# A change to a kernel

A Trainium2 kernel in raw Bass for eight cores. Each change is traced through the code before it is run; then its result is given, and at the end why.

## The inputs

From the reference program:

~~~python
kernel_name = 'mk_seq_postln_d1_jaxref_1024_42c891'
def setup_inputs(seed: int = 0):
    np.random.seed(seed)
    _w = jnp.asarray
    def _L0_attn_setup():
        import jax, jax.numpy as jnp
        import numpy as np
        D_MODEL = 1024
        NUM_HEADS = 16
        HEAD_DIM = D_MODEL // NUM_HEADS
        B, L = (2, 2048)
        key = jax.random.key(seed)
        k1, k2, k3 = jax.random.split(key, 3)
        x = jax.random.normal(k1, (B, L, D_MODEL), dtype=jnp.float32)
        w_qkv = jax.random.normal(k2, (D_MODEL, 3 * D_MODEL), dtype=jnp.float32) / np.sqrt(D_MODEL)
        w_out = jax.random.normal(k3, (D_MODEL, D_MODEL), dtype=jnp.float32) / np.sqrt(D_MODEL)
        return {'x': x, 'w_qkv': w_qkv, 'w_out': w_out}
    _L0_attn_in = _L0_attn_setup()
    def _L0_ffn_setup():
        import jax, jax.numpy as jnp
        import numpy as np
        EPS = 1e-08
        def _ternary_linear(x, w):
            alpha = jnp.mean(jnp.abs(w))
            w_t = jnp.sign(w) * (jnp.abs(w) > 0.5 * alpha).astype(w.dtype)
            w_q = w + jax.lax.stop_gradient(w_t - w)
            d = x.shape[-1]
            rms = jnp.sqrt(jnp.sum(x * x, axis=-1, keepdims=True)) / jnp.sqrt(jnp.asarray(d, x.dtype))
            x_norm = x / (rms + EPS)
            return jnp.einsum('bsd,fd->bsf', x_norm, w_q)
        key = jax.random.key(seed)
        k1, k2, k3 = jax.random.split(key, 3)
        d_model, d_ff = (1024, 4096)
        B, S = (4, 4096)
        x = jax.random.normal(k1, (B, S, d_model), dtype=jnp.float32)
        w_up = jax.random.normal(k2, (d_ff, d_model), dtype=jnp.float32) * 0.02
        w_down = jax.random.normal(k3, (d_model, d_ff), dtype=jnp.float32) * 0.02
        return {'x': x, 'w_up': w_up, 'w_down': w_down}
    _L0_ffn_in = _L0_ffn_setup()
    _d = {
        "L0_attn_x": _L0_attn_in["x"],
        "L0_attn_w_qkv": _L0_attn_in["w_qkv"],
        "L0_attn_w_out": _L0_attn_in["w_out"],
        "L0_ffn_w_up": _L0_ffn_in["w_up"],
        "L0_ffn_w_down": _L0_ffn_in["w_down"],
    }
    _x0 = _d["L0_attn_x"]
    _d["L0_attn_x"] = jax.random.normal(jax.random.fold_in(jax.random.key(seed), 1), (8, 4096, 1024), dtype=_x0.dtype)
    del _x0
    return _d
~~~

## The kernel

This version passes the check below. Parts that the changes do not touch are left out, as marked.

~~~python
from collections import deque
from contextlib import ExitStack
import ml_dtypes
import numpy as np
import concourse.bass as bass
import concourse.mybir as mybir
from concourse.bass_utils import run_bass_kernel_spmd
F32 = mybir.dt.float32
BF16 = mybir.dt.bfloat16
FP8 = mybir.dt.float8e4
AF = mybir.ActivationFunctionType
ALU = mybir.AluOpType
AX = mybir.AxisListType
S = 4096
D = 1024
H = 16
FF = 4096
NP = 8
NCH = 8
NT = 32
NFB = 32
G1 = 4
G2 = NP - G1
EPS_LN = 1e-5
EPS_RMS = 1e-8
KV_SLOT = {0: 0, 1: 1, 2: 2, 3: 3, 5: 0, 6: 1, 7: 2, 4: 3}
W_ORDER = [0, 1, 2, 4, 3, 5, 6, 7]
PARKED = 4
SECOND = [5, 6, 7, 4]
NQS = 6
NPB = 5
BATCH = 1
LAG = 2
MM512, MM256, MM128 = 216.0, 112.0, 58.0
QKV_NS = 16 * MM512 + 32 * MM128
class Filler:
    def __init__(self):
        self.gens = deque()
        self.credit = 0.0
        self.done = 0.0
        self.total = 0.0
        self.later = []
    def add(self, *gens):
        self.gens.extend(gens)
    def left(self):
        return max(self.total - self.done, 0.0)
    def defer(self, pieces, fn):
        self.later.append([pieces, fn])
    def tick(self):
        for item in self.later:
            item[0] -= 1
        due = [fn for left, fn in self.later if left <= 0]
        self.later = [item for item in self.later if item[0] > 0]
        for fn in due:
            fn()
    def step(self):
        while self.gens:
            try:
                cost = next(self.gens[0])
                self.done += cost
                self.tick()
                return cost
            except StopIteration:
                self.gens.popleft()
        return None
    def pull(self, ns):
        self.credit += ns
        while self.credit > 0:
            cost = self.step()
            if cost is None:
                self.credit = 0.0
                return
            self.credit -= cost
    def finish(self):
        while self.step() is not None:
            pass
        while self.later:
            self.tick()
        self.credit = 0.0
def woven(main, every, *small):
    small = deque(small)
    for n, cost in enumerate(main):
        yield cost
        if n % every == every - 1 and small:
            yield from small.popleft()
    for gen in small:
        yield from gen
def blocks(c, js):
    rows = [(j, max(0, j - 4 * c), 0) for j in js]
    if len(js) == 2:
        rows[1] = (js[1], 3, -384)
    return rows
def bound_end(p, c):
    if p == W_ORDER[0] or (p == W_ORDER[-1] and c < 2):
        return c
    return c | 1
class Plan:
    def __init__(self):
        self.rows = []
        self.units = []
        self.fill = {}
        self.turns = [0, 0]
        self.idle = deque([0, 1])
        self.prior = {}
        self.build()
    def put(self, *row):
        self.rows.append(row)
    def take(self, *key):
        k = self.idle.popleft()
        self.turns[k] += 1
        self.fill[key] = (k, self.turns[k])
    def give(self, *key):
        self.idle.append(self.fill[key][0])
    def nth(self, *kinds):
        out = {}
        for row in self.rows:
            if row[0] in kinds:
                out[row[1:]] = len(out) + 1
        return out
    def att_units(self, pairs, c):
        units = [(j,) for j in range(4 * c + 1)]
        units += [(4 * c + 1, 4 * c + 3), (4 * c + 2,)]
        return [(p, c, js) for p in pairs for js in units]
    def build(self):
        put, take, give = self.put, self.take, self.give
        work = Filler()
        pend = deque()
        unmasked = deque()
        seen = set()
        normed_last = [None]
        slot_end, pair_end = {}, {}
        pvs = [0]
        def load_w(n, *parts):
            for part in parts:
                put("load_w", W_ORDER[n], part)
        load_w(0, 1)
        put("load_x", 0, 0)
        put("load_x", 0, 1)
        load_w(0, 0, 2)
        load_w(1, 1, 0, 2)
        for c in range(1, NCH):
            for half in range(2):
                put("load_x", c, half)
        def gemm(part, p, c):
            take(part, p, c)
            for i in range(4):
                put("gemm", part, p, c, i)
                if i < 3:
                    yield 2 * MM512
        def qkv(p, c):
            n = W_ORDER.index(p)
            self.prior["slot", p, c] = slot_end.get(KV_SLOT[p])
            yield from gemm("k", p, c)
            self.prior["sq", "k", p, c] = normed_last[0]
            put("k_out", p, c)
            if p == PARKED:
                put("park_k", c)
            give("k", p, c)
            yield 2 * MM512
            yield from gemm("q", p, c)
            self.prior["sq", "q", p, c] = normed_last[0]
            self.prior["qt", p, c] = pair_end.get(p - 2)
            put("q_out", p, c)
            give("q", p, c)
            work.defer(7, lambda: norm(p, c))
            yield 2 * MM512
            take("v", p, c)
            for t4 in range(4):
                put("v_mm", p, c, t4)
                if t4 < 3:
                    yield 8 * MM128
            if c == NCH - 1 and n + 2 < NP:
                load_w(n + 2, 1, 0, 2)
            put("v_out", p, c)
            if p == PARKED:
                put("park_v", c)
            give("v", p, c)
            yield 8 * MM128
            if p == W_ORDER[-1]:
                free_x(c)
        def norm(p, c):
            take("norm", p, c)
            put("norm", p, c)
            give("norm", p, c)
            normed_last[0] = (p, c)
            if bound_end(p, c) == c:
                work.defer(4, lambda: bound(p, c))
        def bound(p, c):
            take("bound", p, c)
            put("bound", p, c)
            give("bound", p, c)
            seen.update(("bias", p, b) for b in range(NCH)
                        if bound_end(p, b) == c)
        def emit_sc(p, c, js):
            u = len(self.units)
            self.units.append((p, c, js))
            put("sc", u)
            pend.append(u)
            if js[0] >= 4 * c:
                unmasked.append(u)
        def masks(before):
            while unmasked and unmasked[0] < before:
                put("mask", unmasked.popleft())
        def emit_pv():
            u = pend.popleft()
            masks(u + 1)
            p, c, js = self.units[u]
            put("pv", u)
            pvs[0] += 1
            if js[-1] == 4 * c + 2 and c == NCH - 1:
                slot_end[KV_SLOT[p]] = pair_end[p] = pvs[0]
            if js[-1] == 4 * c + 2:
                put("att_out", p, c)
                outs[c] += 1
                load_att()
        outs, next_att = [0] * NCH, [0, 0]
        def load_att():
            c = next_att[0]
            if c < NCH and outs[c] == NP and next_att[1] == c:
                put("load_att", c)
                next_att[0] += 1
        def drain(lag, more):
            while pend and len(pend) > lag + more * (
                    self.units[pend[0]][2][0] == 0):
                emit_pv()
        def fetch(n):
            if n < 128:
                put("wt_load", n)
        def weights():
            for n in range(3):
                fetch(n)
            yield 0.0
            for n in range(64):
                for h in range(2):
                    put("wt_abs", n, h)
                    if h == 1:
                        fetch(n + 3)
                    yield 680.0
            take("thr")
            put("thr")
            give("thr")
            yield 800.0
            for t in range(64):
                for h in range(2):
                    put("wt_neg", t, h)
                    yield 400.0
                    put("wt_ter", t, h)
                    if h == 0:
                        yield 720.0
                put("wt_store", t)
                fetch(t + 67)
                yield 720.0
        side = weights()
        side_credit = [0.0]
        def side_pull(ns):
            side_credit[0] += ns
            while side_credit[0] > 0.0:
                cost = next(side, None)
                if cost is None:
                    return
                side_credit[0] -= cost
        def free_x(c):
            if c < 2:
                put("load_wo", c)
                return
            for _ in side:
                pass
            if c == 2:
                for i in range(4):
                    put("load_xr", i)
            if c < 4:
                put("load_up", 2 * c - 4, c)
                put("load_up", 2 * c - 3, c)
            else:
                put("load_dn", c - 4)
        entries = [(c, p) for c in range(NCH) for p in SECOND]
        def load_q(m):
            if m < len(entries):
                put("load_q", m, *entries[m], len(self.units) if m >= NQS else 0)
        full = sum(4 * c + 2.5 for c in range(NCH))
        order = [(p, c) for c in range(NCH) for p in W_ORDER[:2]]
        order += [(p, c) for p in W_ORDER[2:] for c in range(NCH)]
        side_pace = 64 * 3600.0 / (G1 * full * 0.92 - 45.0)
        work.add(*[qkv(*x) for x in order])
        work.total = len(order) * QKV_NS
        to_do = G1 * full + 2.5 * G2
        first = [(p, c, self.att_units([p], c)) for p in range(G1)
                 for c in range(NCH)]
        for p, c, units in first:
            while ("bias", p, c) not in seen:
                work.step()
            if p == G1 - 1 and c == NCH - 1:
                while ("q_out", 7, 1) not in self.rows:
                    work.step()
                for m in range(4, NQS):
                    load_q(m)
                units = self.att_units(SECOND, 0) + units
            elif p == G1 - 1 and c == NCH - 2:
                while ("bias", 7, 0) not in seen:
                    work.step()
                put("unpark", 0)
                for m in range(4):
                    load_q(m)
            for n in range(0, len(units), BATCH):
                batch = units[n:n + BATCH]
                wide = 0.0
                for unit in batch:
                    emit_sc(*unit)
                    last = unit[2] == (4 * unit[1] + 2,)
                    wide += 0.5 if last else 1.0
                    if last and unit[0] >= G1:
                        load_q(SECOND.index(unit[0]) + NQS)
                masks(len(self.units) - len(batch))
                rate = work.left() / max(to_do, 1.0)
                if p == 0 and c < 5:
                    rate = max(rate, 2 * QKV_NS / (4 * c + 2.5))
                to_do -= wide
                work.pull(rate * wide)
                if p > 0 or c >= 4:
                    side_pull(side_pace * wide)
                drain(LAG, 3 - BATCH)
        work.finish()
        while pend:
            emit_pv()
        put("unpark", 1)
        put("unpark", 2)
        def att_trans(c):
            def tile(tt):
                take("trans", c, tt)
                put("trans", c, tt)
                if tt == 3:
                    next_att[1] += 1
                    load_att()
                put("trans_out", c, tt)
                give("trans", c, tt)
                yield 8 * MM128
            return [tile(tt) for tt in range(4)]
        def proj(i):
            for h in range(2):
                take("proj", i, h)
                for half in range(2):
                    put("proj", i, h, half)
                    if half == 0:
                        yield 4 * MM512
                put("proj_out", i, h)
                give("proj", i, h)
                yield 4 * MM512
            put("ln1", i)
            def normed():
                put("normed", i)
                seen.add(("xn", i))
            work.defer(6, normed)
        def xn_trans(i):
            while ("xn", i) not in seen:
                work.tick()
            take("xn_trans", i)
            put("xn_trans", i)
            give("xn_trans", i)
            yield 8 * MM128
        def up(s):
            for g in range(16):
                take("up", s, g)
                put("up", s, g)
                give("up", s, g)
                if g == 0:
                    while pend:
                        emit_pv()
                n = 8 * s + g // 2 + 4
                if g % 2 == 1 and n < 128:
                    put("load_up", n, None)
        def sums(s):
            take("sums", s)
            put("sums", s)
            give("sums", s)
            yield 60.0
        def down(i):
            for h in range(2):
                take("down", i, h)
                for f in range(8):
                    put("down", i, h, f)
                    if f < 7:
                        yield 4 * MM512
                put("down_out", i, h)
                give("down", i, h)
                yield 4 * MM512
            put("ln2", i)
            def normed():
                put("final", i)
                if i + 4 < NT:
                    put("load_xr", i + 4)
            work.defer(4, normed)
        todo = deque(u for c in range(1, NCH)
                     for u in self.att_units(SECOND, c))
        filler = [0.0, 0.0] + [
            32 * MM512 + 16 * MM128 + (s % 2 == 0) * 32 * MM128
            + (s > 2) * (60 + 128 * MM512) for s in range(2, 16)]
        share = len(todo) / sum(filler)
        owed = 0.0
        for s in range(2, 19):
            gens, late = [], []
            half = s - 2
            prev = s - 3
            trans = []
            if s % 2 == 0 and 0 <= half < 16:
                trans = att_trans(half // 2)
            if 0 <= prev < 16:
                gens.append(woven(down(2 * prev), 3, sums(prev), *trans))
            else:
                gens += trans
            if 0 <= half < 16:
                gens += [proj(2 * half), proj(2 * half + 1)]
                trans = [xn_trans(2 * half), xn_trans(2 * half + 1)]
            else:
                trans = []
            if 0 <= prev < 16:
                gens.append(woven(down(2 * prev + 1), 5, *trans))
            else:
                late = trans
            work.add(*gens)
            if s < 16:
                owed += share * filler[s]
                count = 2 * round(owed / 2) if s < 15 else len(todo)
                owed -= count
                units = [todo.popleft() for _ in range(count)]
                pace = filler[s] / len(units)
                if s == 2:
                    pace *= 2.0
                for n in range(0, len(units), 2):
                    for p, c, js in units[n:n + 2]:
                        emit_sc(p, c, js)
                        if js == (4 * c + 2,):
                            load_q(4 * c + SECOND.index(p) + NQS)
                    work.pull(pace * len(units[n:n + 2]))
                    drain(LAG, 1)
                work.add(*late)
            work.finish()
            if 0 <= half < 16:
                up(half)
class Waits:
    def __init__(self, engine):
        self.engine = engine
        self.met = {}
    def wait_ge(self, sem, value):
        if value > self.met.get(sem.name, 0):
            self.met[sem.name] = value
            self.engine.wait_ge(sem, value)
def turn(sems, n):
    return sems[n % len(sems)], 16 * (n // len(sems) + 1)
def build_program():
    nc = bass.Bass("TRN2", target_bir_lowering=False)
    x_h = nc.dram_tensor("x", [S, D], F32, kind="ExternalInput")
    xt_h = nc.dram_tensor("xt", [NCH, 128, 8 * 512], F32, kind="ExternalInput")
    wqkv_h = nc.dram_tensor("w_qkv", [NP, 3, 128, 1024], F32,
                            kind="ExternalInput")
    wout_h = nc.dram_tensor("w_out", [D, D], F32, kind="ExternalInput")
    wup_h = nc.dram_tensor("w_up", [NFB, 128, 1024], F32, kind="ExternalInput")
    wdn_h = nc.dram_tensor("w_down", [NFB, 128, 1024], F32,
                           kind="ExternalInput")
    out_h = nc.dram_tensor("out", [S, D], F32, kind="ExternalOutput")
    att_h = nc.dram_tensor("att_s", [S, D], BF16)
    q_h = nc.dram_tensor("q_s", [G2, 128, S], BF16)
    k_h = nc.dram_tensor("k_s", [128, S], BF16)
    v_h = nc.dram_tensor("v_s", [128, NT * 130], BF16)
    wup8_h = nc.dram_tensor("wup8_s", [128, NFB * 1024], FP8)
    wdn8_h = nc.dram_tensor("wdn8_s", [128, NFB * 1024], FP8)
# ... lines 466 to 474 left out
    pw_h = nc.inline_tensor(np.tile(np.array([[0.5, -0.5, -1.0]],
                                             np.float32), (128, 1)), "pw")
    ctx = ExitStack()
    def sb(stack, name, shape, dtype):
        return stack.enter_context(nc.sbuf_tensor(name, shape, dtype))
# ... lines 480 to 484 left out
    def power(k, n):
        return bass.AP(pw, k, [[3, 128], [0, n]])
# ... lines 487 to 494 left out
    pb = sb(ctx, "pb", [128, NPB, 2, 512], BF16)
    qs = sb(ctx, "qs", [128, NQS, 512], BF16)
    ast = sb(ctx, "ast", [128, 2, 4, 128], BF16)
    park = ExitStack()
# ... lines 499 to 502 left out
    one = ExitStack()
    xT = sb(one, "xT", [128, NCH, 8, 512], BF16)
    qt = sb(one, "qt", [128, 2, S], BF16)
    wq = sb(one, "wq", [128, 2, 3, 8, 128], BF16)
# ... lines 507 to 530 left out
    def keys(p, c, j, h):
        if p == PARKED and c == 0:
            return k0[64 * h:64 * h + 64, 128 * j:128 * j + 128]
        return kt[64 * h:64 * h + 64, KV_SLOT[p], 128 * j:128 * j + 128]
    def values(p, c, j, h):
        if p == PARKED and c == 0:
            return v0[:, j, 65 * h:65 * h + 65]
        return vs[:, KV_SLOT[p], j, 65 * h:65 * h + 65]
    sc = [ctx.enter_context(nc.psum_tensor(f"sc{i}", [128, 2, 512], F32))
          for i in range(2)]
    pv = ctx.enter_context(nc.psum_tensor("pv", [128, 2, 512], F32))
    mm = [ctx.enter_context(nc.psum_tensor(f"mm{i}", [128, 512], F32))
          for i in range(2)]
    mmb = [m.bitcast(BF16) for m in mm]
    def sem(name):
        return ctx.enter_context(nc.semaphore(name))
    def sem_ring(name, n):
        return [sem(f"{name}{i}") for i in range(n)]
# ... lines 549 to 563 left out
    const_in = sem("const_in")
    x_in = sem_ring("x_in", 16)
    wq_in = sem_ring("wq_in", 6)
    q_out = sem_ring("q_out", 2)
    ast_out = sem_ring("ast_out", 2)
    wr_in = sem_ring("wr_in", 3)
    ter_out = sem_ring("ter_out", 2)
    qs_in = sem_ring("qs_in", NQS)
    kpk_out, vpk_out = sem_ring("kpk_out", 2), sem_ring("vpk_out", 2)
    k_in, v_in = sem_ring("k_in", 3), sem_ring("v_in", 3)
# ... lines 574 to 576 left out
    up_in = sem_ring("up_in", 4)
    xr_in = sem_ring("xr_in", 4)
    y_out = sem_ring("y_out", 4)
    plan = Plan()
    rows, units, fill, prior = plan.rows, plan.units, plan.fill, plan.prior
    PART = {"q": 0, "k": 1, "v": 2}
    n_w = {key: n - 1 for key, n in plan.nth("load_w").items()}
    n_qst = {key: n - 1 for key, n in plan.nth("q_out").items()
             if key[0] >= G1}
    n_qst = {key: i for i, key in enumerate(n_qst)}
    n_att = plan.nth("att_out")
    n_bias = plan.nth("bound")
    bias_order = list(n_bias)
    n_kx = {}
    for row in rows:
        if row[0] == "norm" and row[2] > 0:
            n_kx[row[1:]] = len(n_kx) + 1
    n_sq = {}
    for row in rows:
        if row[0] in ("k_out", "q_out"):
            n_sq[row[0][0], row[1], row[2]] = len(n_sq) + 1
    pv_at = {units[row[1]]: n + 1 for n, row in
             enumerate(r for r in rows if r[0] == "pv")}
    mask_at, exp_at = {}, {}
    for row in rows:
        if row[0] == "mask":
            mask_at[row[1]] = len(mask_at) + 1
    def att_end(p):
        return pv_at[p, NCH - 1, (4 * NCH - 2,)]
    def unparked(sems, c, j):
        return sems[0 if c == 0 else 1 if j < 8 else 2], 16
    with ctx, two, nc.Block("main") as block:
        @block.tensor
        def _(e):
            w = Waits(e)
            atts = 0
            for row in rows:
                kind = row[0]
                if kind == "gemm":
                    part, p, c, i = row[1:]
                    k, n = fill[part, p, c]
                    if i == 0:
                        w.wait_ge(*turn(wq_in, n_w[p, PART[part]]))
                        w.wait_ge(emptied[k], n - 1)
                    wt = wq[:, W_ORDER.index(p) % 2]
                    for ch in (2 * i, 2 * i + 1):
                        w.wait_ge(*turn(x_in, 2 * c + ch // 4))
                        ins = e.matmul(mm[k][:], wt[:, PART[part], ch, :],
                                       xT[:, c, ch, :], start=(ch == 0),
                                       stop=(ch == 7))
                    if i == 3:
                        ins.then_inc(filled[k], 1)
                elif kind == "v_mm":
                    p, c, t4 = row[1:]
                    k, n = fill["v", p, c]
                    if t4 == 0:
                        w.wait_ge(*turn(wq_in, n_w[p, 2]))
                        w.wait_ge(emptied[k], n - 1)
                    wt = wq[:, W_ORDER.index(p) % 2]
                    for ch in range(8):
                        ins = e.matmul(mm[k][:, 128 * t4:128 * t4 + 128],
                                       xT[:, c, ch, 128 * t4:128 * t4 + 128],
                                       wt[:, 2, ch, :], start=(ch == 0),
                                       stop=(ch == 7))
                    if t4 == 3:
                        ins.then_inc(filled[k], 1)
                elif kind == "norm":
                    p, c = row[1:]
                    k, n = fill["norm", p, c]
                    w.wait_ge(const_in, 80)
                    w.wait_ge(sq_done, n_sq["q", p, c])
                    w.wait_ge(emptied[k], n - 1)
                    for v in range(8):
                        ins = e.matmul(
                            mm[k][:, 2 * v:2 * v + 2],
                            sqb[:, v // 4,
                                128 * (v % 4):128 * (v % 4) + 128],
                            bass.AP(blk, 0, [[128, 128], [64, 2]]),
                            start=True, stop=True)
                    ins.then_inc(filled[k], 1)
                elif kind == "bound":
                    p, c = row[1:]
                    k, n = fill["bound", p, c]
                    col = p * NCH + c
                    kn, nn = fill["norm", p, c]
                    w.wait_ge(emptied[kn], nn)
                    if c > 0:
                        w.wait_ge(kx_done, n_kx[p, c])
                    w.wait_ge(emptied[k], n - 1)
                    for v in range(4):
                        ins = e.matmul(
                            mm[k][:, 128 * v:128 * v + 128],
                            bass.AP(kqx, 4 * col + v,
                                    [[256, 128], [0, 128]]),
                            idn[:], start=True, stop=True)
                    ins.then_inc(filled[k], 1)
                elif kind == "thr":
                    k, n = fill["thr",]
                    w.wait_ge(const_in, 80)
                    w.wait_ge(thr_done, 1)
                    w.wait_ge(emptied[k], n - 1)
                    e.matmul(mm[k][:, 0:2], onef[:], thr[:, 0:2], start=True,
                             stop=True).then_inc(filled[k], 1)
                elif kind == "sc":
                    u = row[1]
                    p, c, js = units[u]
                    if p < G1:
                        q = qt[:, p % 2, 512 * c:512 * c + 512]
                        k, n = fill["q", p, c]
                        w.wait_ge(emptied[k], n)
                    else:
                        m = 4 * c + SECOND.index(p)
                        q = qs[:, m % NQS]
                        w.wait_ge(*turn(qs_in, m))
                    if p == PARKED:
                        w.wait_ge(*unparked(k_in, c, js[-1]))
                    else:
                        k, n = fill["k", p, js[-1] // 4]
                        w.wait_ge(emptied[k], n)
                    w.wait_ge(exp_done, u - 1)
                    for j, r, shift in blocks(c, js):
                        for h in range(2):
                            ins = e.matmul(
                                sc[u % 2][:, h, 128 * r + shift:512 + shift],
                                keys(p, c, j, h),
                                q[64 * h:64 * h + 64, 128 * r:512], start=True,
                                stop=True, tile_position=(64 * h, 0))
                    ins.then_inc(sc_done, 1)
                elif kind == "pv":
                    u = row[1]
                    p, c, js = units[u]
                    if u in mask_at:
                        w.wait_ge(masked, mask_at[u])
                    else:
                        w.wait_ge(exp_done, u + 1)
                    if p == PARKED:
                        w.wait_ge(*unparked(v_in, c, js[-1]))
                    else:
                        k, n = fill["v", p, js[-1] // 4]
                        w.wait_ge(emptied[k], n)
                    if js[0] == 0:
                        w.wait_ge(att_done, atts)
                    tail = [4 * c, 4 * c + 1, 4 * c + 2, 4 * c + 2]
                    for j, r, shift in blocks(c, js):
                        for h in range(2):
                            for s in range(r, 4):
                                ins = e.matmul(
                                    pv[:, h, 66 * s:66 * s + 65],
                                    pb[:, u % NPB, h, 128 * s + shift:
                                       128 * s + shift + 128],
                                    values(p, c, j, h),
                                    start=(j == 0 and s == 0),
                                    stop=(j == tail[s]), skip_group_check=True)
                    ins.then_inc(pv_done, 1)
                elif kind == "att_out":
                    atts += 1
                elif kind == "trans":
# ... lines 734 to 736 left out
                    w.wait_ge(att_in, 16 * (c + 1))
                    for ch in range(8):
                        ins = e.transpose(mmb[k][:, 128 * ch:128 * ch + 128],
                                          atto[:, tt, 128 * ch:128 * ch + 128],
                                          idn[:])
                    ins.then_inc(filled[k], 1)
                elif kind == "proj":
                    i, h, half = row[1:]
                    k, n = fill["proj", i, h]
                    if half == 0:
                        w.wait_ge(emptied[k], n - 1)
                        ka, na = fill["trans", i // 4, i % 4]
                        w.wait_ge(emptied[ka], na)
                        for c in range(2):
                            w.wait_ge(wo_in[c], 16)
                    for ch in range(4 * half, 4 * half + 4):
                        ins = e.matmul(
                            mm[k][:],
                            aT[:, ch, 128 * (i % 4):128 * (i % 4) + 128],
                            wo[:, ch, 512 * h:512 * h + 512], start=(ch == 0),
                            stop=(ch == 7))
                    if half == 1:
                        ins.then_inc(filled[k], 1)
                elif kind == "xn_trans":
                    i = row[1]
                    k, n = fill["xn_trans", i]
                    w.wait_ge(emptied[k], n - 1)
                    w.wait_ge(xn_done, i + 1)
                    for ch in range(8):
                        ins = e.transpose(mmb[k][:, 128 * ch:128 * ch + 128],
                                          xn[:, i % 2, 128 * ch:128 * ch + 128],
                                          idn[:])
                    ins.then_inc(filled[k], 1)
                elif kind == "up":
                    s, g = row[1:]
# ... lines 772 to 777 left out
                    for b in range(2):
                        for ch in range(8):
                            ins = e.matmul(mm[k][:, 256 * b:256 * b + 256],
                                           wup8[:, (2 * g + b) % 16, ch, :],
                                           xnT[:, ch, :], start=(ch == 0),
                                           stop=(ch == 7))
                    ins.then_inc(filled[k], 1)
                elif kind == "sums":
                    s = row[1]
# ... lines 787 to 789 left out
                    for t in range(2):
                        ins = e.matmul(mm[k][:, t:t + 1],
                                       acc[:, 128 * t:128 * t + 128],
                                       onef[:, 0:1], start=True, stop=True)
                    ins.then_inc(filled[k], 1)
                elif kind == "down":
                    i, h, f = row[1:]
# ... lines 797 to 799 left out
                    for fb in range(4 * f, 4 * f + 4):
                        kg, ng = fill["up", i // 2, fb // 2]
                        w.wait_ge(emptied[kg], ng)
                        w.wait_ge(dn_in[fb // 8], 16)
                        ins = e.matmul(
                            mm[k][:],
                            hT[:, fb, 128 * (i % 2):128 * (i % 2) + 128],
                            wdn8[:, fb, 512 * h:512 * h + 512],
                            start=(fb == 0), stop=(fb == NFB - 1))
                    if f == 7:
                        ins.then_inc(filled[k], 1)
        @block.vector
        def _(e):
# ... lines 813 to 817 left out
            e.memset(bass.AP(vpk, 64, [[2 * 4 * 130, 128], [65, 2 * 4 * 2]]),
                     1.0).then_inc(ones_set, 1)
            for row in rows:
                kind = row[0]
                if kind == "k_out":
# ... lines 823 to 830 left out
                    else:
                        if prior["slot", p, c] is not None:
                            w.wait_ge(pv_done, prior["slot", p, c])
                        dst = kt[:, KV_SLOT[p], 512 * c:512 * c + 512]
                    e.tensor_copy(dst, mm[k][:]).then_inc(emptied[k], 1)
                elif kind == "q_out":
                    p, c = row[1:]
                    k, n = fill["q", p, c]
                    w.wait_ge(filled[k], n)
                    if p < G1:
                        if prior["qt", p, c] is not None:
                            w.wait_ge(pv_done, prior["qt", p, c])
                        dst = qt[:, p % 2, 512 * c:512 * c + 512]
                    else:
                        i = n_qst[p, c]
                        if i >= 2:
                            w.wait_ge(*turn(q_out, i - 2))
                            old = [x for x in n_qst if n_qst[x] == i - 2][0]
                            w.wait_ge(sq_done, n_sq["q", old[0], old[1]])
                        dst = qst[:, i % 2]
                    e.tensor_copy(dst, mm[k][:]).then_inc(emptied[k], 1)
                elif kind == "v_out":
                    p, c = row[1:]
# ... lines 854 to 1017 left out
                elif kind == "normed":
# ... lines 1019 to 1026 left out
                    else:
                        for a in (1, 2):
                            w.wait_ge(*turn(q_out, len(n_qst) - a))
                        w.wait_ge(sq_done, len(n_sq))
                        k, n = fill["norm", W_ORDER[-1], NCH - 1]
                        w.wait_ge(filled[k], n)
# ... lines 1033 to 1107 left out
        def _(e):
            w = Waits(e)
            for row in rows:
                kind = row[0]
                if kind == "sc":
# ... lines 1113 to 1118 left out
                    if u >= NPB:
                        w.wait_ge(pv_done, pv_at[units[u - NPB]])
                    e.activation(pb[:, u % NPB, :, off:512],
                                 sc[u % 2][:, :, off:512], AF.Exp,
                                 bias=bias[:, col:col + 1], scale=0.125
                                 ).then_inc(exp_done, 1)
                elif kind == "up":
# ... lines 1126 to 1131 left out
                    e.activation(
                        hT[:, 2 * g:2 * g + 2, :].rearrange("p a n -> p (a n)"),
                        mm[k][:], AF.Gelu).then_inc(emptied[k], 1)
        @block.gpsimd
        def _(e):
            w = Waits(e)
            links = 0
            for row in rows:
                kind = row[0]
                if kind == "load_w":
# ... lines 1142 to 1146 left out
                    e.dma_start(
                        wq[:, n % 2, part],
                        wqkv_h[p, part].rearrange("p (c n) -> p c n", n=128)
                    ).then_inc(turn(wq_in, n_w[p, part])[0], 16)
                elif kind == "load_x":
                    c, half = row[1:]
                    e.dma_start(
                        xT[:, c, 4 * half:4 * half + 4],
                        xt_h[c, :, 2048 * half:2048 * half + 2048]
                        .rearrange("p (c n) -> p c n", n=512)
                    ).then_inc(x_in[2 * c + half], 16)
                elif kind in ("k_out", "q_out"):
                    p, c = row[1:]
# ... lines 1160 to 1244 left out
        def _(e):
# ... lines 1246 to 1249 left out
            for row in rows:
                kind = row[0]
                if kind == "q_out":
                    p, c = row[1:]
                    if p >= G1:
# ... lines 1255 to 1257 left out
                        e.dma_start(q_h[p - G1, :, 512 * c:512 * c + 512],
                                    qst[:, i % 2]
                                    ).then_inc(turn(q_out, i)[0], 16)
                elif kind == "att_out":
                    p, c = row[1:]
# ... lines 1263 to 1298 left out
                elif kind == "unpark":
# ... lines 1300 to 1306 left out
                    else:
                        w.wait_ge(pv_done, att_end(G1 - 1))
                        kd = kt[:, KV_SLOT[PARKED], 128 * a:128 * b]
                        vd = vs[:, KV_SLOT[PARKED], a:b]
# ... lines 1311 to 1314 left out
                elif kind == "load_q":
                    m, c, p, done = row[1:]
                    w.wait_ge(*turn(q_out, n_qst[p, c]))
                    if done > 0:
                        w.wait_ge(sc_done, done)
# ... lines 1320 to 1382 left out
_NC_CACHE = {}
def kernel(L0_attn_x, L0_attn_w_qkv, L0_attn_w_out, L0_ffn_w_up,
# ... lines 1385 to 1390 left out
    B = x.shape[0]
# ... lines 1392 to 1411 left out
~~~

## The check

Each version is built for the chip and then run in the instruction-level simulator with its race detector on. The run must end, and the outputs must be finite and agree with the reference within bounds. A version can fail by a data race, a semaphore race, a deadlock, NaN or inf, wrong values, a read of memory that it has not written, or a refusal by the build. The simulator fills memory that was never written with NaN and refuses most reads of bytes that still belong to an earlier tile. The race detector takes semaphore waits and drains, with what follows from them, as order. Queue order serves between TensorE's matmuls and transposes, except in the row-tile case below; on another engine it does not order a compute instruction's write after an earlier compute instruction's read, whatever the distance. It also counts as data races, when nothing orders them, two engines on one PSUM bank and 32-partition quadrant, reads included; two matmuls from different row tiles of one tiling mode into one bank and quadrant; and two Pool instructions in which different Q7 cores both read or both write the same 16 partitions, the cores being counted from each operand's start partition. A wait on an engine's compute instruction covers its earlier compute instructions. Most reads of SBUF or PSUM bytes last written under another tensor's name are refused, padding included.

## Change 1, to the kernel above

~~~diff
--- before.py
+++ after.py
@@ -29,7 +29,7 @@
 SECOND = [5, 6, 7, 4]
 NQS = 6
 NPB = 5
-BATCH = 1
+BATCH = 2
 LAG = 2
 MM512, MM256, MM128 = 216.0, 112.0, 58.0
 QKV_NS = 16 * MM512 + 32 * MM128
@@ -143,10 +143,10 @@
                 put("load_x", c, half)
         def gemm(part, p, c):
             take(part, p, c)
-            for i in range(4):
+            for i in range(8):
                 put("gemm", part, p, c, i)
-                if i < 3:
-                    yield 2 * MM512
+                if i < 7:
+                    yield MM512
         def qkv(p, c):
             n = W_ORDER.index(p)
             self.prior["slot", p, c] = slot_end.get(KV_SLOT[p])
@@ -156,26 +156,26 @@
             if p == PARKED:
                 put("park_k", c)
             give("k", p, c)
-            yield 2 * MM512
+            yield MM512
             yield from gemm("q", p, c)
             self.prior["sq", "q", p, c] = normed_last[0]
             self.prior["qt", p, c] = pair_end.get(p - 2)
             put("q_out", p, c)
             give("q", p, c)
-            work.defer(7, lambda: norm(p, c))
-            yield 2 * MM512
+            work.defer(14, lambda: norm(p, c))
+            yield MM512
             take("v", p, c)
-            for t4 in range(4):
-                put("v_mm", p, c, t4)
-                if t4 < 3:
-                    yield 8 * MM128
+            for i in range(8):
+                put("v_mm", p, c, i)
+                if i < 7:
+                    yield 4 * MM128
             if c == NCH - 1 and n + 2 < NP:
                 load_w(n + 2, 1, 0, 2)
             put("v_out", p, c)
             if p == PARKED:
                 put("park_v", c)
             give("v", p, c)
-            yield 8 * MM128
+            yield 4 * MM128
             if p == W_ORDER[-1]:
                 free_x(c)
         def norm(p, c):
@@ -184,7 +184,7 @@
             give("norm", p, c)
             normed_last[0] = (p, c)
             if bound_end(p, c) == c:
-                work.defer(4, lambda: bound(p, c))
+                work.defer(8, lambda: bound(p, c))
         def bound(p, c):
             take("bound", p, c)
             put("bound", p, c)
@@ -284,41 +284,46 @@
         work.add(*[qkv(*x) for x in order])
         work.total = len(order) * QKV_NS
         to_do = G1 * full + 2.5 * G2
-        first = [(p, c, self.att_units([p], c)) for p in range(G1)
-                 for c in range(NCH)]
-        for p, c, units in first:
+        first = [unit for p in range(G1) for c in range(NCH)
+                 for unit in (self.att_units(SECOND, 0)
+                              if (p, c) == (G1 - 1, NCH - 1) else [])
+                 + self.att_units([p], c)]
+        def ready(p, c):
             while ("bias", p, c) not in seen:
                 work.step()
-            if p == G1 - 1 and c == NCH - 1:
+            if p == SECOND[0] and ("q_out", 7, 1) not in self.rows:
                 while ("q_out", 7, 1) not in self.rows:
                     work.step()
                 for m in range(4, NQS):
                     load_q(m)
-                units = self.att_units(SECOND, 0) + units
-            elif p == G1 - 1 and c == NCH - 2:
+            elif (p, c) == (G1 - 1, NCH - 2) and (
+                    "unpark", 0) not in self.rows:
                 while ("bias", 7, 0) not in seen:
                     work.step()
                 put("unpark", 0)
                 for m in range(4):
                     load_q(m)
-            for n in range(0, len(units), BATCH):
-                batch = units[n:n + BATCH]
-                wide = 0.0
-                for unit in batch:
-                    emit_sc(*unit)
-                    last = unit[2] == (4 * unit[1] + 2,)
-                    wide += 0.5 if last else 1.0
-                    if last and unit[0] >= G1:
-                        load_q(SECOND.index(unit[0]) + NQS)
-                masks(len(self.units) - len(batch))
-                rate = work.left() / max(to_do, 1.0)
-                if p == 0 and c < 5:
-                    rate = max(rate, 2 * QKV_NS / (4 * c + 2.5))
-                to_do -= wide
-                work.pull(rate * wide)
-                if p > 0 or c >= 4:
-                    side_pull(side_pace * wide)
-                drain(LAG, 3 - BATCH)
+        for n in range(0, len(first), BATCH):
+            batch = first[n:n + BATCH]
+            for p, c, js in batch:
+                ready(p, c)
+            wide = 0.0
+            for unit in batch:
+                emit_sc(*unit)
+                last = unit[2] == (4 * unit[1] + 2,)
+                wide += 0.5 if last else 1.0
+                if last and unit[0] >= G1:
+                    load_q(SECOND.index(unit[0]) + NQS)
+            masks(len(self.units) - len(batch))
+            p, c = batch[0][:2]
+            rate = work.left() / max(to_do, 1.0)
+            if p == 0 and c < 5:
+                rate = max(rate, 2 * QKV_NS / (4 * c + 2.5))
+            to_do -= wide
+            work.pull(rate * wide)
+            if p > 0 or c >= 4:
+                side_pull(side_pace * wide)
+            drain(LAG, 3 - BATCH)
         work.finish()
         while pend:
             emit_pv()
@@ -619,26 +624,26 @@
                         w.wait_ge(*turn(wq_in, n_w[p, PART[part]]))
                         w.wait_ge(emptied[k], n - 1)
                     wt = wq[:, W_ORDER.index(p) % 2]
-                    for ch in (2 * i, 2 * i + 1):
-                        w.wait_ge(*turn(x_in, 2 * c + ch // 4))
-                        ins = e.matmul(mm[k][:], wt[:, PART[part], ch, :],
-                                       xT[:, c, ch, :], start=(ch == 0),
-                                       stop=(ch == 7))
-                    if i == 3:
+                    w.wait_ge(*turn(x_in, 2 * c + i // 4))
+                    ins = e.matmul(mm[k][:], wt[:, PART[part], i, :],
+                                   xT[:, c, i, :], start=(i == 0),
+                                   stop=(i == 7))
+                    if i == 7:
                         ins.then_inc(filled[k], 1)
                 elif kind == "v_mm":
-                    p, c, t4 = row[1:]
+                    p, c, i = row[1:]
+                    t4, half = divmod(i, 2)
                     k, n = fill["v", p, c]
-                    if t4 == 0:
+                    if i == 0:
                         w.wait_ge(*turn(wq_in, n_w[p, 2]))
                         w.wait_ge(emptied[k], n - 1)
                     wt = wq[:, W_ORDER.index(p) % 2]
-                    for ch in range(8):
+                    for ch in range(4 * half, 4 * half + 4):
                         ins = e.matmul(mm[k][:, 128 * t4:128 * t4 + 128],
                                        xT[:, c, ch, 128 * t4:128 * t4 + 128],
                                        wt[:, 2, ch, :], start=(ch == 0),
                                        stop=(ch == 7))
-                    if t4 == 3:
+                    if i == 7:
                         ins.then_inc(filled[k], 1)
                 elif kind == "norm":
                     p, c = row[1:]
~~~

### Trace

1. Hunks in order.
 - `BATCH = 2`: score units go out in twos, and `drain(LAG, 3 - BATCH)` becomes `drain(2, 1)`. This touches the `pb` ring (5), the `sc` ring (2) and the order of rows.
 - `gemm`: eight pieces of one `ch` each, in banks `mm[k]`.
 - `qkv`: the v part has eight pieces of four matmuls; the norm deferral goes from 7 to 14 ticks, the bound deferral from 4 to 8.
 - Main loop: one flat list `first`. A function `ready(p, c)` replaces the per-chunk preamble, with new guards on the `unpark` and `load_q` rows. This touches `qs` and `qs_in`.
 - TensorE: `gemm` and `v_mm` bodies are cut to the finer pieces, and `filled` is raised at `i == 7`.

2. `gemm` pieces. For i = 0..7 each does one matmul, `start=(i == 0)`, `stop=(i == 7)`. The x wait is `turn(x_in, 2 * c + i // 4)`: i=0..3 waits half 0, i=4..7 half 1, as `ch // 4` did. `then_inc(filled[k], 1)` sits at i=7, so there is still one increment per fill. The eight costs add to 8*216, as four of 2*216 did.

3. `v_mm` pieces. `divmod(i, 2)`: i=0 gives t4=0, ch 0..3; i=1 gives t4=0, ch 4..7; i=7 gives t4=3, ch 4..7. Could a start clear an unfinished group in the bank? The groups run one after the other, each ending at ch 7 before the next ch 0. Rows that slip between the halves use `sc`, `pv` or the other `mm`, since `take` holds this one. The Trainium skill's PSUM page makes `first_mm` clear only the bits of its bank and quadrants, so the half-done group survives.

4. Deferrals. `q_out` is put with norm at 14. Its own yield is tick 1, seven v yields are ticks 2 to 8, the last v yield is tick 9, and the next qkv job's k yields are 10 to 16. Norm fires at 14, in the middle of the next k gemm. The next `k_out` comes in step 17, so `normed_last` is already set for `prior["sq", "k", ...]`. Bound fires at 22, inside the q yields 18 to 24, before `q_out` in step 25. The generator holds one `mm` bank and norm or bound takes the other and gives it back at once, so `idle` is never empty.

5. Batch of two against the `pb` ring. Before a batch `pend` is at most 3 (2, or 3 if the head has `js[0] == 0`). At the second emission of a batch, u, the pending units are at most u-4..u-1, so pv(u-5) is already a row. The exp of u waits `pv_at[units[u - NPB]]`, an earlier row. `sc` u waits `exp_done, u - 1`, also earlier rows. `masks(u + 1)` precedes each pv. No cycle arises here.

6. Where batches straddle. A chunk has 4c+3 units; cumulative starts are 0, 3, 10, 21, 36, 55, 78, 105, with 136 per pair. 136 is even, so pairs 0 to 3 start on a batch. For pair 3, chunk 6 starts at 78, a batch start. At position 104 the batch is [(3,6,(26,)), (5,0,(0,))], followed by the rest of the 12 `SECOND` units and then (3,7).

7. `qt` reuse. q(2,0) may be put before pair 0 ends, with `pair_end.get(0)` None. Is `qt` then overwritten under a reader? TensorE's reader of chunk 0 is sc(0,0), already earlier on TensorE than the q gemm, and `q_out` waits `filled[k]`, which covers it. Closed.

8. `ready(3, 6)`. The guard is `("unpark", 0) not in self.rows`; the first call finds it absent, steps until `("bias", 7, 0)`, puts `unpark 0` and calls `load_q(0..3)`. bias(7,0) arrives 22 ticks after q_out(7,0): 9 finish qkv(7,0), 13 more are inside qkv(7,1). Progress is then at least 57 + 13/24 = 57.54 of 64 qkv jobs. q_out(7,1) is put at step 16 of qkv(7,1), about 57.67.

9. `ready(5, 0)`. The old code ran, without a condition, `while ("q_out", 7, 1) not in self.rows: work.step()` and then `for m in range(4, NQS): load_q(m)`. The new line is
 `if p == SECOND[0] and ("q_out", 7, 1) not in self.rows:`
 with the `load_q` loop inside it. Question: is q_out(7,1) already a row when batch 104 is made ready? If so, `load_q(4)` and `load_q(5)` are never put.

10. Count of progress. `full` = 4*28 + 8*2.5 = 132, so `to_do` starts at 4*132 + 10 = 538. The rate is `work.left() / to_do`, and each pull lowers left by about rate*wide, so left/to_do holds steady; forced steps and the raised rate for p=0, c<5 only lower it. The starting ratio is 64/538 = 0.119 jobs per unit.
 - Before batch 104, `to_do` = 0.5 + 10 + 30.5 = 41, so left is at most about 0.119*41 = 4.9 jobs, progress at least 59.1.
 - From the forced point of step 8: left 6.46 over `to_do` 67, rate 0.096, 26 units pulled, +2.5 jobs: about 60.0.
 - Both exceed 57.67 by more than a job, while a pull can be off only by one piece (1/24 job). The second pull or so inside (3,6) already passes it.
 So the guard is false at the first `ready(5, 0)`, and the `elif` does not match (5,0). The loop for m = 4, 5 is skipped for good.

11. Other sources of m=4 or 5. In the first phase `load_q(SECOND.index(unit[0]) + NQS)` gives m = 6, 7, 8, 9. In the second, `load_q(4 * c + SECOND.index(p) + NQS)` with c >= 1 gives m >= 10. None gives 4 or 5.

12. Follow to the machine. For c=0 the `SECOND` units use m=0..3, loaded. m=6..9 go to slots 0..3. In the second phase, `todo` begins with (5,1,(0,)): m = 4*1 + 0 = 4, and TensorE does `w.wait_ge(*turn(qs_in, m))`, that is `qs_in[4] >= 16*(4//6+1) = 16`. The next increment of `qs_in[4]` is by m=10, put after `sc` of (5,1)'s last unit with `done = len(self.units)`, and its issuer does `w.wait_ge(sc_done, done)`. That count includes the very `sc` that is blocked. TensorE and that queue wait on each other; no other row raises `qs_in[4]`.

13. Anything earlier? The lines after the `load_q` wait are partly left out, but the row list itself lacks m=4 and 5. Row order before that point keeps its waits (steps 2 to 8). No race or unwritten read is met first: `qs` slot 4 is never read, because the wait stands before the matmul.

14. Weighing. The piece splitting and batching look sound. The moved guard drops two `load_q` rows on the only schedule the plan makes, so TensorE is expected to stop for ever at the first second-phase score of pair 5, chunk 1. The forecast is a deadlock.

Verdict before the run: it deadlocks (chance of passing: 4 in 100).

### Result

The version deadlocked.

~~~text
DeadlockException: Deadlock detected!
simulate(): machine quiescent with 5 timeline(s) still parked — deadlock:
  Core 0: PE waits for SP, SP waits for PE.
  Core 0: PE is stuck at I-10403 (EventSemaphore, just before kernel.py:704): qs_in4 (Sem166) is 0 and must be >= 16. SP I-34520 (DMACopy, kernel.py:1325) would add 16, but comes 1 instruction after I-34519, where SP is stuck; 3 more instructions would add to it.
  Core 0: SP is stuck at I-34519 (EventSemaphore, just before kernel.py:1325): sc_done (Sem102) is 556 and must be >= 563. PE I-10406 (Matmult, kernel.py:704) would add 1, but comes 3 instructions after I-10403, where PE is stuck; 531 more instructions would add to it.
  Core 0: PL is stuck at I-33419 (EventSemaphore, just before kernel.py:1210): ag1_done (Sem116) is 0 and must be >= 1. DVE I-26386 (BNStatsAggregate, kernel.py:1021) would add 1, but comes 18 instructions after I-26368, where DVE is stuck; 31 more instructions would add to it.
  Core 0: DVE is stuck at I-26368 (EventSemaphore, just before kernel.py:1002): filled0 (Sem100) is 156 and must be >= 157. PE I-10418 (Matmult, kernel.py:744) would add 1, but comes 15 instructions after I-10403, where PE is stuck; 230 more instructions would add to it.
  Core 0: ACT is stuck at I-30698 (EventSemaphore, just before kernel.py:1126): sc_done (Sem102) is 556 and must be >= 557. PE I-10406 (Matmult, kernel.py:704) would add 1, but comes 3 instructions after I-10403, where PE is stuck; 531 more instructions would add to it.
~~~

## Trying a fix

Steps 9 to 12 found this fault: PE waits for `qs_in4` >= 16 (m=4), while SP waits for `sc_done` 563, that is 556 plus seven (5,1) scores, before m=10. The guard must test its own `load_q` row, so that m=4 and 5 are put exactly once.

~~~diff
--- before.py
+++ after.py
@@ -292,5 +292,6 @@
             while ("bias", p, c) not in seen:
                 work.step()
-            if p == SECOND[0] and ("q_out", 7, 1) not in self.rows:
+            if p == SECOND[0] and (
+                    "load_q", 4, *entries[4], 0) not in self.rows:
                 while ("q_out", 7, 1) not in self.rows:
                     work.step()
~~~

The first `ready(5, 0)` puts m=4 and 5 before any `SECOND` score; later calls find the row `("load_q", 4, 1, 5, 0)` and add none. Slots 4 and 5 are then unused, the q rows needed already stand, and m=6 follows. The two early loads wait only for `q_out`, so no cycle is added. The remaining risk is a second-phase fault that the stop hid, but that phase's loop is unchanged. Chance of passing: 90 in 100.

The patched version passed the check.

The run confirms that the two added `load_q` rows end the deadlock and that no later fault was hidden behind it in the simulator; the patched version was not run on a chip. The patch cures the fault: it restores loads that the program lacked, adds no wait beyond theirs, and gives up no part of the change. The similar `unpark` guard already tests its own row, so no other printed place needs mending.

## Why change 1 failed

The deciding rule, from the code and the message, is that a semaphore wait needs an increment that does not itself depend on what the waiter issues after that wait. Before the change, the loop for m = 4, 5 ran without a condition, once, at `p == G1 - 1 and c == NCH - 1`, so how far the paced work had come did not matter. A chip would hang too, since the loads are absent from the program; the Trainium skill's page on debugging hangs lists unsatisfiable waits as a cause.

The trace in hindsight. Steps 9 to 12 decided it, with the right cause; step 10's pacing arithmetic made the skip certain, and the message fits it.

Step 12 is false in "no other row raises `qs_in[4]`": m = 16, 22 and 28 raise it too, the message's "3 more instructions", all behind m = 10 on SP.

The first run settles that nothing the check reports comes before this wait. The missing m = 5 load would stop the wait on `qs_in[5]` in the same way; that was not run alone. Step 13 rested partly on left-out lines. The patched version settles, for the simulator, the split pieces, deferrals and batching of steps 2 to 7 taken together.

To carry over. When a once-per-phase action becomes a guarded one in a flattened loop, check that the guard tests for the action's own trace. A precondition that other paced work can meet first makes the action vanish, so list every index the later waits need.
